# Final gated-update phase: reordering of TensorE transposes for the next pair's layernorm, and trimmed signatures of two VectorE helpers

A Trainium2 kernel in raw Bass, reviewed for correctness before it was run.

## The reference

~~~python
import numpy as np
import jax
import jax.numpy as jnp
def _softmax(x, axis=-1):
    return jax.nn.softmax(x, axis=axis)
def _gelu(x):
    return jax.nn.gelu(x, approximate=True)
def _silu(x):
    return jax.nn.silu(x)
def _sigmoid(x):
    return jax.nn.sigmoid(x)
def _layernorm(x, axis=-1, eps=1e-05):
    m = jnp.mean(x, axis=axis, keepdims=True)
    v = jnp.var(x, axis=axis, keepdims=True)
    return (x - m) / jnp.sqrt(v + eps)
def _scatter_add(tgt, idx, src, axis=0):
    return tgt.at[idx].add(src)
def _segment_sum(src, seg, n):
    return jax.ops.segment_sum(src, seg, n)
kernel_name = 'mk_xattn_seq_d2_seqx_r4_8bc5f0'
def setup_inputs(seed: int=0):
    np.random.seed(seed)
    _w = jnp.asarray
    def _rec_inputs():
        import jax
        import jax.numpy as jnp
        _rk = jax.random.key(seed)
        x = -0.0002928 + 1 * jax.random.normal(jax.random.fold_in(_rk, 1), (16, 112, 256), jnp.float32)
        _lenS = 112 - jax.random.randint(jax.random.fold_in(_rk, 7), (16,), 0, max(1, 112 // 4) + 1, jnp.int32)
        _lenS2 = 375 - jax.random.randint(jax.random.fold_in(_rk, 8), (16,), 0, max(1, 375 // 4) + 1, jnp.int32)
        _ctx_768P = jax.random.normal(jax.random.fold_in(_rk, 11), (16, 16, 192), jnp.float32)
        _ctx_768c = jax.random.dirichlet(jax.random.fold_in(_rk, 511), 0.3 * jnp.ones((16,), jnp.float32), (16, 375))
        _ctx_768t = jnp.einsum('bsk,bkd->bsd', _ctx_768c, _ctx_768P)
        _ctx_768t = _ctx_768t * jax.lax.rsqrt(jnp.mean(jnp.square(_ctx_768t)) + 1e-12) * 0.953939
        ctx_768 = -0.00055796 + 0.999787 * (_ctx_768t + 0.3 * jax.random.normal(jax.random.fold_in(_rk, 611), (16, 375, 192), jnp.float32))
        return (x, ctx_768)
    x, ctx_768 = _rec_inputs()
    def _L0_xattn_setup():
        import jax, jax.numpy as jnp
        import numpy as np
        DEPTH = 4
        DIM = 256
        HEADS = 16
        DIM_HEAD = 64
        INNER = HEADS * DIM_HEAD
        MLP = 1024
        CTX = 192
        SCALE = DIM_HEAD ** (-0.5)
        EPS = 1e-05
        def _ln(x, g, b):
            mu = jnp.mean(x, axis=-1, keepdims=True)
            var = jnp.mean(jnp.square(x - mu), axis=-1, keepdims=True)
            return (x - mu) * jax.lax.rsqrt(var + EPS) * g + b
        def _heads(t):
            b, n, _ = t.shape
            return t.reshape(b, n, HEADS, DIM_HEAD).transpose(0, 2, 1, 3)
        def _mha(q, k, v):
            attn = jax.nn.softmax(jnp.einsum('bhqd,bhkd->bhqk', q, k) * SCALE, axis=-1)
            out = jnp.einsum('bhqk,bhkd->bhqd', attn, v)
            b, h, n, d = out.shape
            return out.transpose(0, 2, 1, 3).reshape(b, n, h * d)
        key = jax.random.key(seed)
        ks = jax.random.split(key, 12)
        def rn(k, shape, s=0.02):
            return jax.random.normal(k, shape, jnp.float32) * s
        return {'x': jax.random.normal(ks[0], (2, 512, DIM), jnp.float32), 'context': jax.random.normal(ks[1], (2, 256, CTX), jnp.float32), 'ln1_g': jnp.ones((DEPTH, DIM), jnp.float32), 'ln1_b': jnp.zeros((DEPTH, DIM), jnp.float32), 'w_qkv': rn(ks[2], (DEPTH, DIM, 3 * INNER)), 'w_sa_o': rn(ks[3], (DEPTH, INNER, DIM)), 'b_sa_o': jnp.zeros((DEPTH, DIM), jnp.float32), 'ln2_g': jnp.ones((DEPTH, DIM), jnp.float32), 'ln2_b': jnp.zeros((DEPTH, DIM), jnp.float32), 'w_q': rn(ks[4], (DEPTH, DIM, INNER)), 'w_kv': rn(ks[5], (DEPTH, CTX, 2 * INNER)), 'w_ca_o': rn(ks[6], (DEPTH, INNER, DIM)), 'b_ca_o': jnp.zeros((DEPTH, DIM), jnp.float32), 'ln3_g': jnp.ones((DEPTH, DIM), jnp.float32), 'ln3_b': jnp.zeros((DEPTH, DIM), jnp.float32), 'w_ff1': rn(ks[7], (DEPTH, DIM, MLP)), 'b_ff1': jnp.zeros((DEPTH, MLP), jnp.float32), 'w_ff2': rn(ks[8], (DEPTH, MLP, DIM)), 'b_ff2': jnp.zeros((DEPTH, DIM), jnp.float32)}
    _L0_xattn_all = _L0_xattn_setup()
    _L0_xattn_in = {k: v for k, v in _L0_xattn_all.items() if k in ('ln1_g', 'ln1_b', 'w_qkv', 'w_sa_o', 'b_sa_o', 'ln2_g', 'ln2_b', 'w_q', 'w_kv', 'w_ca_o', 'b_ca_o', 'ln3_g', 'ln3_b', 'w_ff1', 'b_ff1', 'w_ff2', 'b_ff2')}
    del _L0_xattn_all
    def _L1_xattn_setup():
        import jax, jax.numpy as jnp
        import numpy as np
        LN_EPS = 1e-05
        def _ln(x, g, b):
            m = jnp.mean(x, axis=-1, keepdims=True)
            v = jnp.mean((x - m) ** 2, axis=-1, keepdims=True)
            return (x - m) / jnp.sqrt(v + LN_EPS) * g + b
        key = jax.random.key(seed)
        ks = jax.random.split(key, 8)
        B, N, S, D, T = (16, 64, 512, 256, 192)
        def xavier(k, shape):
            fan_in, fan_out = shape
            lim = (6.0 / (fan_in + fan_out)) ** 0.5
            return jax.random.uniform(k, shape, minval=-lim, maxval=lim, dtype=jnp.float32)
        return {'prev_states': jax.random.normal(ks[0], (B, N, D), dtype=jnp.float32), 'input_tokens': jax.random.normal(ks[1], (B, S, T), dtype=jnp.float32), 'W_proj': xavier(ks[2], (T, D)), 'b_proj': jnp.zeros((D,), jnp.float32), 'g_state': jnp.ones((D,), jnp.float32), 'beta_state': jnp.zeros((D,), jnp.float32), 'g_input': jnp.ones((D,), jnp.float32), 'beta_input': jnp.zeros((D,), jnp.float32), 'g_out': jnp.ones((D,), jnp.float32), 'beta_out': jnp.zeros((D,), jnp.float32), 'W_u': xavier(ks[3], (2 * D, D)), 'b_u': jnp.full((D,), -1.0, jnp.float32), 'W_r': xavier(ks[4], (2 * D, D)), 'b_r': jnp.zeros((D,), jnp.float32), 'W_n': xavier(ks[5], (2 * D, D)), 'b_n': jnp.zeros((D,), jnp.float32)}
    _L1_xattn_all = _L1_xattn_setup()
    _L1_xattn_in = {k: v for k, v in _L1_xattn_all.items() if k in ('W_proj', 'b_proj', 'g_state', 'beta_state', 'g_input', 'beta_input', 'g_out', 'beta_out', 'W_u', 'b_u', 'W_r', 'b_r', 'W_n', 'b_n')}
    del _L1_xattn_all
    return {'x': x, 'ctx_768': ctx_768, 'L0_xattn_ln1_g': _L0_xattn_in['ln1_g'], 'L0_xattn_ln1_b': _L0_xattn_in['ln1_b'], 'L0_xattn_w_qkv': _L0_xattn_in['w_qkv'], 'L0_xattn_w_sa_o': _L0_xattn_in['w_sa_o'], 'L0_xattn_b_sa_o': _L0_xattn_in['b_sa_o'], 'L0_xattn_ln2_g': _L0_xattn_in['ln2_g'], 'L0_xattn_ln2_b': _L0_xattn_in['ln2_b'], 'L0_xattn_w_q': _L0_xattn_in['w_q'], 'L0_xattn_w_kv': _L0_xattn_in['w_kv'], 'L0_xattn_w_ca_o': _L0_xattn_in['w_ca_o'], 'L0_xattn_b_ca_o': _L0_xattn_in['b_ca_o'], 'L0_xattn_ln3_g': _L0_xattn_in['ln3_g'], 'L0_xattn_ln3_b': _L0_xattn_in['ln3_b'], 'L0_xattn_w_ff1': _L0_xattn_in['w_ff1'], 'L0_xattn_b_ff1': _L0_xattn_in['b_ff1'], 'L0_xattn_w_ff2': _L0_xattn_in['w_ff2'], 'L0_xattn_b_ff2': _L0_xattn_in['b_ff2'], 'L1_xattn_W_proj': _L1_xattn_in['W_proj'], 'L1_xattn_b_proj': _L1_xattn_in['b_proj'], 'L1_xattn_g_state': _L1_xattn_in['g_state'], 'L1_xattn_beta_state': _L1_xattn_in['beta_state'], 'L1_xattn_g_input': _L1_xattn_in['g_input'], 'L1_xattn_beta_input': _L1_xattn_in['beta_input'], 'L1_xattn_g_out': _L1_xattn_in['g_out'], 'L1_xattn_beta_out': _L1_xattn_in['beta_out'], 'L1_xattn_W_u': _L1_xattn_in['W_u'], 'L1_xattn_b_u': _L1_xattn_in['b_u'], 'L1_xattn_W_r': _L1_xattn_in['W_r'], 'L1_xattn_b_r': _L1_xattn_in['b_r'], 'L1_xattn_W_n': _L1_xattn_in['W_n'], 'L1_xattn_b_n': _L1_xattn_in['b_n']}
def reference(x, ctx_768, L0_xattn_ln1_g, L0_xattn_ln1_b, L0_xattn_w_qkv, L0_xattn_w_sa_o, L0_xattn_b_sa_o, L0_xattn_ln2_g, L0_xattn_ln2_b, L0_xattn_w_q, L0_xattn_w_kv, L0_xattn_w_ca_o, L0_xattn_b_ca_o, L0_xattn_ln3_g, L0_xattn_ln3_b, L0_xattn_w_ff1, L0_xattn_b_ff1, L0_xattn_w_ff2, L0_xattn_b_ff2, L1_xattn_W_proj, L1_xattn_b_proj, L1_xattn_g_state, L1_xattn_beta_state, L1_xattn_g_input, L1_xattn_beta_input, L1_xattn_g_out, L1_xattn_beta_out, L1_xattn_W_u, L1_xattn_b_u, L1_xattn_W_r, L1_xattn_b_r, L1_xattn_W_n, L1_xattn_b_n):
    import jax
    import jax.numpy as jnp
    def _L0_xattn_ref(x, context, ln1_g, ln1_b, w_qkv, w_sa_o, b_sa_o, ln2_g, ln2_b, w_q, w_kv, w_ca_o, b_ca_o, ln3_g, ln3_b, w_ff1, b_ff1, w_ff2, b_ff2):
        import jax, jax.numpy as jnp
        import numpy as np
        DEPTH = 4
        DIM = 256
        HEADS = 16
        DIM_HEAD = 64
        INNER = HEADS * DIM_HEAD
        MLP = 1024
        CTX = 192
        SCALE = DIM_HEAD ** (-0.5)
        EPS = 1e-05
        def _ln(x, g, b):
            mu = jnp.mean(x, axis=-1, keepdims=True)
            var = jnp.mean(jnp.square(x - mu), axis=-1, keepdims=True)
            return (x - mu) * jax.lax.rsqrt(var + EPS) * g + b
        def _heads(t):
            b, n, _ = t.shape
            return t.reshape(b, n, HEADS, DIM_HEAD).transpose(0, 2, 1, 3)
        def _mha(q, k, v):
            attn = jax.nn.softmax(jnp.einsum('bhqd,bhkd->bhqk', q, k) * SCALE, axis=-1)
            out = jnp.einsum('bhqk,bhkd->bhqd', attn, v)
            b, h, n, d = out.shape
            return out.transpose(0, 2, 1, 3).reshape(b, n, h * d)
        for i in range(DEPTH):
            h = _ln(x, ln1_g[i], ln1_b[i])
            qkv = h @ w_qkv[i]
            q, k, v = jnp.split(qkv, 3, axis=-1)
            sa = _mha(_heads(q), _heads(k), _heads(v)) @ w_sa_o[i] + b_sa_o[i]
            x = sa + x
            h = _ln(x, ln2_g[i], ln2_b[i])
            q = h @ w_q[i]
            kv = context @ w_kv[i]
            k, v = jnp.split(kv, 2, axis=-1)
            ca = _mha(_heads(q), _heads(k), _heads(v)) @ w_ca_o[i] + b_ca_o[i]
            x = ca + x
            h = _ln(x, ln3_g[i], ln3_b[i])
            ff = jax.nn.gelu(h @ w_ff1[i] + b_ff1[i], approximate=False) @ w_ff2[i] + b_ff2[i]
            x = ff + x
        return x
    def _L1_xattn_ref(prev_states, input_tokens, W_proj, b_proj, g_state, beta_state, g_input, beta_input, g_out, beta_out, W_u, b_u, W_r, b_r, W_n, b_n):
        import jax, jax.numpy as jnp
        import numpy as np
        LN_EPS = 1e-05
        def _ln(x, g, b):
            m = jnp.mean(x, axis=-1, keepdims=True)
            v = jnp.mean((x - m) ** 2, axis=-1, keepdims=True)
            return (x - m) / jnp.sqrt(v + LN_EPS) * g + b
        D = prev_states.shape[-1]
        tok = input_tokens @ W_proj + b_proj
        scores = jnp.einsum('bnd,bsd->bns', prev_states, tok) / jnp.sqrt(jnp.float32(D))
        attn = jax.nn.softmax(scores, axis=-1)
        routed = jnp.einsum('bns,bsd->bnd', attn, tok)
        ps_n = _ln(prev_states, g_state, beta_state)
        in_n = _ln(routed, g_input, beta_input)
        concat = jnp.concatenate([ps_n, in_n], axis=-1)
        u = jax.nn.sigmoid(concat @ W_u + b_u)
        r = jax.nn.sigmoid(concat @ W_r + b_r)
        reset_in = jnp.concatenate([r * ps_n, in_n], axis=-1)
        cand = jnp.tanh(reset_in @ W_n + b_n)
        new_state = (1.0 - u) * prev_states + u * cand
        return _ln(new_state, g_out, beta_out)
    x = _L0_xattn_ref(x, ctx_768, L0_xattn_ln1_g, L0_xattn_ln1_b, L0_xattn_w_qkv, L0_xattn_w_sa_o, L0_xattn_b_sa_o, L0_xattn_ln2_g, L0_xattn_ln2_b, L0_xattn_w_q, L0_xattn_w_kv, L0_xattn_w_ca_o, L0_xattn_b_ca_o, L0_xattn_ln3_g, L0_xattn_ln3_b, L0_xattn_w_ff1, L0_xattn_b_ff1, L0_xattn_w_ff2, L0_xattn_b_ff2)
    x = _L1_xattn_ref(x, ctx_768, L1_xattn_W_proj, L1_xattn_b_proj, L1_xattn_g_state, L1_xattn_beta_state, L1_xattn_g_input, L1_xattn_beta_input, L1_xattn_g_out, L1_xattn_beta_out, L1_xattn_W_u, L1_xattn_b_u, L1_xattn_W_r, L1_xattn_b_r, L1_xattn_W_n, L1_xattn_b_n)
    return x
_drawn_inputs = setup_inputs
def setup_inputs(seed=0):
    import zlib
    import numpy as np
    out = dict(_drawn_inputs(seed))
    spreads = {'L0_xattn_ln1_g': (1.0, 0.6),
     'L0_xattn_ln1_b': (0.0, 0.1),
     'L0_xattn_b_sa_o': (0.0, 0.1),
     'L0_xattn_ln2_g': (1.0, 0.6),
     'L0_xattn_ln2_b': (0.0, 0.8),
     'L0_xattn_b_ca_o': (0.0, 0.1),
     'L0_xattn_ln3_g': (1.0, 0.2),
     'L0_xattn_ln3_b': (0.0, 0.37),
     'L0_xattn_b_ff1': (0.0, 0.1),
     'L0_xattn_b_ff2': (0.0, 0.1),
     'L1_xattn_b_proj': (0.0, 0.1),
     'L1_xattn_g_state': (1.0, 0.2),
     'L1_xattn_beta_state': (0.0, 0.295),
     'L1_xattn_g_input': (1.0, 0.2),
     'L1_xattn_beta_input': (0.0, 0.1),
     'L1_xattn_g_out': (1.0, 0.2),
     'L1_xattn_beta_out': (0.0, 0.1),
     'L1_xattn_b_u': (-1.0, 0.2),
     'L1_xattn_b_r': (0.0, 0.8),
     'L1_xattn_b_n': (0.0, 0.1)}
    factors = {'L0_xattn_w_q': 8.0}
    for name, (base, spread) in spreads.items():
        noise = np.random.default_rng([zlib.crc32(name.encode()), seed]).standard_normal(out[name].shape)
        drawn = base * np.exp(spread * noise) if base else spread * noise
        out[name] = jnp.asarray(drawn.astype(out[name].dtype))
    for name, factor in factors.items():
        out[name] = (out[name] * factor).astype(out[name].dtype)
    return out
~~~

## The kernel before

This version passed the check below.

Parts that the change does not touch are left out, as marked.

~~~python
import concourse.bass as bass
from concourse import mybir
from contextlib import ExitStack
INPUTS = ['x', 'ctx_768',
          'L0_xattn_ln1_g', 'L0_xattn_ln1_b', 'L0_xattn_w_qkv', 'L0_xattn_w_sa_o', 'L0_xattn_b_sa_o',
          'L0_xattn_ln2_g', 'L0_xattn_ln2_b', 'L0_xattn_w_q', 'L0_xattn_w_kv', 'L0_xattn_w_ca_o', 'L0_xattn_b_ca_o',
          'L0_xattn_ln3_g', 'L0_xattn_ln3_b', 'L0_xattn_w_ff1', 'L0_xattn_b_ff1', 'L0_xattn_w_ff2', 'L0_xattn_b_ff2',
          'L1_xattn_W_proj', 'L1_xattn_b_proj', 'L1_xattn_g_state', 'L1_xattn_beta_state',
          'L1_xattn_g_input', 'L1_xattn_beta_input', 'L1_xattn_g_out', 'L1_xattn_beta_out',
          'L1_xattn_W_u', 'L1_xattn_b_u', 'L1_xattn_W_r', 'L1_xattn_b_r', 'L1_xattn_W_n', 'L1_xattn_b_n']
def xattn_stack_kernel(nc, x, ctx_768, ln1_g, ln1_b, w_qkv, w_sa_o, b_sa_o, ln2_g, ln2_b, w_q, w_kv, w_ca_o, b_ca_o,
                       ln3_g, ln3_b, w_ff1, b_ff1, w_ff2, b_ff2, W_proj, b_proj, g_state, beta_state,
                       g_input, beta_input, g_out, beta_out, W_u, b_u, W_r, b_r, W_n, b_n, out):
    f32 = mybir.dt.float32
    f32r = mybir.dt.float32r
    ALU = mybir.AluOpType
    ACT = mybir.ActivationFunctionType
    AX = mybir.AxisListType
    ds = bass.ds
    B, T, D = x.shape
    S, C = ctx_768.shape[1:]
    L = w_qkv.shape[0]
    INNER = w_q.shape[2]
    DH = 64
    H = INNER // DH
    HP = H // 2
    SP = S + S % 2
    KT = 3
    KC = S // KT
    CL = C - 128
    PAIRS = B // 2
    T2 = 2 * T
    BLK = 1024
    SLOTS = 4
    ROUNDS = B // 4
    SCALE = DH ** -0.5
    SCALE_OUT = float(D) ** -0.5
    EPS = 1e-5
    PHASES = 3
    SA_J, CA_J, FF_J, L1_J = 18, 38, 4, 12
    ctx = ExitStack()
    with ctx:
        def sb(name, shape, dt=f32):
            return ctx.enter_context(nc.sbuf_tensor(name, shape, dt))
        def sem(name):
            return ctx.enter_context(nc.semaphore(name))
        X = sb("X", [T, B, D])
        WH = sb("WH", [128, 8 * BLK], f32r)
        WL = sb("WL", [128, 8 * BLK], f32r)
# ... lines 50 to 62 left out
        V = sb("V", [128, 2, KT * INNER])
# ... lines 64 to 67 left out
        CT = sb("CT", [128, 2, 3, SP], f32r)
        P = sb("P", [T, 2, 4 * T])
        PT = sb("PT", [128, 2, 4 * T])
# ... lines 71 to 76 left out
        O = sb("O", [128, 2, 8 * DH])
# ... lines 78 to 82 left out
        OB = sb("OB", [T, L * PHASES, D])
        hcols = sb("hcols", [128, 4])
        LNV = 2 * L + 2
        FF_V = 6 * LNV
# ... lines 87 to 106 left out
        GO = O[0:T, 0, :].rearrange("p (v d) -> p v d", v=2)
        BP = O[0:KC, 1, 0:D]
# ... lines 109 to 112 left out
        def bank(name):
            return ctx.enter_context(nc.psum_tensor(name, [128, 512], f32))
        PJ = [bank(f"proj{i}") for i in range(2)]
        SC = [bank(f"scores{i}") for i in range(2)]
        TR = [bank(f"probsT{i}") for i in range(2)]
        OA = [bank(f"attn{i}") for i in range(2)]
        ctx_banks = [(SC[0], TR[0]), (SC[1], TR[1]), (OA[0], PJ[0]), (OA[1], PJ[1])]
        ctxT = nc.dram_tensor("ctxT_scratch", (B, 128, 3 * SP), f32).ap()
# ... lines 121 to 153 left out
        PRIME = 1
# ... lines 155 to 177 left out
        SA_BLOCKS = [(2, rows_of(w_qkv, 0, INNER, BLK)), (4, rows_of(w_qkv, 0, 2 * INNER, BLK)),
# ... lines 179 to 181 left out
        CA_BLOCKS = [(0, rows_of(w_q, 0, 0, BLK)), (1, rows_of(w_q, 1, 0, BLK)),
# ... lines 183 to 185 left out
        FF_BLOCKS = [(0, rows_of(w_ff1, 0, 0, BLK)), (1, rows_of(w_ff1, 1, 0, BLK)),
# ... lines 187 to 191 left out
        PER_LAYER = len(SA_BLOCKS) + len(CA_BLOCKS) + len(FF_BLOCKS)
        SHARED = {"sa": (2, 3, 4, 5), "ca": (14, 15), "ff": (18, 19)}
        LOW_BY_POOL = (2,)
        LAYER_BLOCKS = SA_BLOCKS + CA_BLOCKS + FF_BLOCKS
# ... lines 196 to 280 left out
        def _(pool):
# ... lines 282 to 305 left out
            def layer_blocks(blocks, lay, powers):
                pool.wait_ge(ln_rstd, powers)
                for n in blocks:
                    for s, v in last_use(n, lay):
                        pool.wait_ge(s, PRIME + v)
                    split_block(n, LAYER_BLOCKS[n][0], BLK, loads(n, lay), highs(n, lay),
                                split_until(n - 1, lay))
            def power(event, src, dst, ready, done, per=1):
                pool.wait_ge(ready, event)
                nc.gpsimd.tensor_tensor(dst, src, mhalf[0:T, 0:2], ALU.pow).then_inc(done, 1)
            power(1, vare[:, :], rstd[:, :], ln_var, ln_rstd)
            with pool.Fori(0, L) as lay:
# ... lines 318 to 324 left out
                with pool.Fori(0, PAIRS) as pair:
                    pool.wait_ge(w_split[7 % SLOTS], split_until(7, lay))
                    pool.wait_ge(ln_rstd, lay * (PHASES * PAIRS) + pair + 1)
                    power(lay * (PHASES * PAIRS) + pair + 2, vare[:, :], rstd[:, :], ln_var, ln_rstd)
                layer_blocks(range(8, 14), lay, lay * (PHASES * PAIRS) + PAIRS + 1)
                with pool.Fori(0, PAIRS) as pair:
                    pool.wait_ge(w_split[13 % SLOTS], split_until(13, lay))
                    it = lay * PAIRS + pair
                    pool.wait_ge(ca["qz_done"], PRIME + it * (8 * HP))
                    pool.wait_ge(ln_rstd, lay * (PHASES * PAIRS) + PAIRS + pair + 1)
                    power(lay * (PHASES * PAIRS) + PAIRS + pair + 2, vare[:, :], rstd[:, :], ln_var, ln_rstd)
                    pool.wait_ge(ln_rstd, lay * (PHASES * PAIRS) + PAIRS + pair + 2)
                    for hp in range(2 * HP):
                        b, h2 = hp // HP, hp % HP
# ... lines 339 to 356 left out
                with pool.Fori(0, PAIRS) as pair:
                    pool.wait_ge(ca["qz_done"], PRIME + (lay + 1) * (PAIRS * 8 * HP))
                    pool.wait_ge(ln_rstd, lay * (PHASES * PAIRS) + 2 * PAIRS + pair + 1)
                    power(lay * (PHASES * PAIRS) + 2 * PAIRS + pair + 2, vare[:, :], rstd[:, :], ln_var, ln_rstd)
            high = L * PER_LAYER * 2
            for m, (blk, cn, src) in enumerate(L1_BLOCKS):
                if m == 0:
                    pool.wait_ge(ln_rstd, L * (PHASES * PAIRS) + 1)
                    pool.wait_ge(ca["y_ready"], PRIME + L * PAIRS * 2)
                if m == 1:
# ... lines 367 to 369 left out
            with pool.Fori(0, PAIRS) as pair:
                pool.wait_ge(w_split[4 % SLOTS], split_until(4, L))
                pool.wait_ge(ln_rstd, L * (PHASES * PAIRS) + pair + 1)
                power(L * (PHASES * PAIRS) + pair + 2, vare[:, :], rstd[:, :], ln_var, ln_rstd)
                pool.wait_ge(ln_rstd, L * (PHASES * PAIRS) + pair + 2)
                power(pair * 2 + 1, vare[:, :], rstd[:, :], l1["var"], l1["rstd"])
                pool.wait_ge(l1["rstd"], pair * 2 + 1)
                power(pair * 2 + 2, vare[:, :], rstd[:, :], l1["var"], l1["rstd"])
        @block.tensor
        def _(pe):
# ... lines 380 to 383 left out
            def turn(o, src, n):
                return nc.tensor.transpose(o, src, ident[0:n, 0:n])
            def ln_turn(banks, event, pj=None, j=0):
                for b in range(2):
                    if pj:
                        pj(j + b)
                    pe.wait_ge(ln_xn, event * 2 + b + 1)
                    turn(banks[b][:, 0:T], xn[:, b, 0:128], T)
                    turn(banks[b][:, T:T2], xn[:, b, 128:256], T).then_inc(ln_turned, 1)
            def wait_block(n, lay):
                pe.wait_ge(w_split[n % SLOTS], split_until(n, lay))
# ... lines 395 to 411 left out
            with pe.Fori(0, L) as lay:
                git0 = lay * (PHASES * PAIRS)
                with pe.Fori(0, PAIRS) as pair:
# ... lines 415 to 417 left out
                    for i in range(2):
# ... lines 419 to 421 left out
                        pe.wait_ge(ca["pt_done"][i], PRIME + lay * (PAIRS * H))
                        pe.wait_ge(ca["o_done"][i], PRIME + lay * (PAIRS * 2))
                    it = lay * PAIRS + pair
                    pb = it * (SA_J // 2)
# ... lines 426 to 460 left out
                    def turn_out(i, j):
                        o = pj(j)
                        pe.wait_ge(sa["o_done"][i % 2], PRIME + it * 2 + i // 2 + 1)
                        for c in range(4):
                            last = turn(o[:, c * T:(c + 1) * T], O[0:T, i % 2, c * 128:(c + 1) * 128], T)
# ... lines 466 to 472 left out
                    for s in range(2, 11):
# ... lines 474 to 485 left out
                        if 0 <= g < 8:
                            i = g // 2
                            pe.wait_ge(sa["pt_done"][g % 2], PRIME + it * 4 + g // 2 + 1)
                            if g % 2 == 0:
                                pe.wait_ge(sa["o_done"][i % 2], PRIME + it * 2 + i // 2)
                            if g % 4 == 0:
                                pj_out(8 + 2 * (g // 4))
# ... lines 493 to 516 left out
                with pe.Fori(0, PAIRS) as pair:
                    for i in range(2):
                        pe.wait_ge(sa["pj_done"][i], PRIME + (lay + 1) * (PAIRS * SA_J // 2))
                        pe.wait_ge(sa["pt_done"][i], PRIME + (lay + 1) * (PAIRS * 4))
                        pe.wait_ge(sa["y_done"][i], PRIME + (lay + 1) * PAIRS)
                        pe.wait_ge(sa["o_done"][i], PRIME + (lay + 1) * (PAIRS * 2))
                        wait_block(8 + i, lay)
                    pe.wait_ge(sa["exp_done"], PRIME + (lay + 1) * (PAIRS * 8))
# ... lines 525 to 557 left out
                    def turn_out(i):
                        o = pj(CA_JOBS[("ot", i)])
                        pe.wait_ge(ca["o_done"][i % 2], PRIME + it * 2 + i // 2 + 1)
                        for c in range(4):
                            last = turn(o[:, c * T:(c + 1) * T], O[0:T, i % 2, c * 128:(c + 1) * 128], T)
# ... lines 563 to 592 left out
                    def attend(h):
                        i, b = h // 8, h // H
                        pe.wait_ge(ca["pt_done"][h % 2], PRIME + it * H + h // 2 + 1)
                        if h % 8 == 0:
                            pe.wait_ge(ca["o_done"][i % 2], PRIME + it * 2 + i // 2)
                        if h % H == 0:
                            pj_out(CA_JOBS[("v", b, 4)])
                            pj_out(CA_JOBS[("v", b, 5)])
                        oc = (h % 8) * DH
                        for t in range(KT):
# ... lines 603 to 607 left out
                    for job in CA_ORDER:
# ... lines 609 to 618 left out
                        elif job[0] == "ln":
                            ln_turn([PJ[CA_JOBS[job] % 2], PJ[(CA_JOBS[job] + 1) % 2]], git0 + PAIRS + pair + 1,
                                    pj, CA_JOBS[job])
                        elif job[0] == "ot":
                            turn_out(job[1])
                        elif job[0] == "y":
# ... lines 625 to 633 left out
                with pe.Fori(0, PAIRS) as pair:
# ... lines 635 to 644 left out
                    for q in range(4):
                        o = pj(q)
                        for a in range(2):
                            for k in range(2):
                                w = wcol(k, (2 * q + a) * 128, 128)
                                last = three(o[:, a * T2:(a + 1) * T2], WH[:, w], WL[:, w], hTh[:, k, :], hTl[:, k, :],
                                             k == 0, k == 1)
                        last.then_inc(ff["f_ready"], 1)
                    ln_turn([SC[0], SC[1]], git0 + 2 * PAIRS + pair + 1)
                    for i in range(2):
                        wait_block(18 + i, lay)
# ... lines 656 to 671 left out
            with pe.Fori(0, PAIRS) as pair:
# ... lines 673 to 680 left out
                for b in range(2):
                    for k in range(2):
                        last = turn(o[:, k * T2 + b * T:k * T2 + (b + 1) * T], xs[:, b, k * 128:(k + 1) * 128], T)
                last.then_inc(l1["x_ready"], 1)
                for b in range(2):
                    pe.wait_ge(ctx_in[b], PRIME + 16 * (pair + L * PAIRS))
                    for m in range(2):
# ... lines 688 to 691 left out
                        nc.tensor.matmul(o[:, 0:SP], WL[:, wl], CT[:, b, 2, :], start=False, stop=True) \
                            .then_inc(l1["tok_ready"], 1)
                pe.wait_ge(ln_low, L * (PHASES * PAIRS) + pair + 1)
                def tokens(b):
                    for n, ts in enumerate(((0, 1), (2,))):
# ... lines 697 to 712 left out
                for b in range(2):
                    pe.wait_ge(l1["exp_done"], pair * 2 + b + 1)
                    pe.wait_ge(l1["pt_done"][b], PRIME + pair)
                    for t in range(KT):
                        last = turn(TR[b][0:KC, t * T:(t + 1) * T], P[:, b, t * KC:(t + 1) * KC], T)
                    last.then_inc(l1["t_ready"], 1)
                pj_out(7)
# ... lines 720 to 724 left out
                    for t in range(KT):
                        last = nc.tensor.matmul(OA[b][0:T, 0:D], PT[0:KC, b, t * T:(t + 1) * T], tok[b][:, t, :],
                                                start=t == 0, stop=t == KT - 1)
                    last.then_inc(l1["o_ready"], 1)
                    if b == 0:
                        o_r = pj(9)
                o_u = pj(10)
                def gate_half(o, blk, m, h, l, rows):
                    for k in range(2):
                        w = wcol(blk, (rows + k) * D + m * 128, 128)
                        last = three(o[:, m * T2:(m + 1) * T2], WH[:, w], WL[:, w], h[:, k, :], l[:, k, :],
                                     rows == 0 and k == 0, rows == 2 and k == 1)
                    return last
                r_banks, u_banks = (o_r, SC[0]), (o_u, SC[1])
                for m in range(2):
                    gate_half(r_banks[m], 4, m, hTh, hTl, 0)
                wait_block(3, L)
                for m in range(2):
                    gate_half(u_banks[m], 2, m, hTh, hTl, 0)
                for b in range(2):
                    pe.wait_ge(l1["norm"], pair * 2 + b + 1)
                    for k in range(2):
                        last = turn(TR[b][:, k * T:(k + 1) * T], routed[:, b, k * 128:(k + 1) * 128], T)
                    last.then_inc(l1["in_ready"], 1)
                pe.wait_ge(l1["in_low"], pair + 1)
                for banks, blk in ((r_banks, 4), (u_banks, 2)):
                    for m in range(2):
                        last = gate_half(banks[m], blk, m, inTh, inTl, 2)
                    last.then_inc(l1["g_ready"], 1)
                ln_turn([TR[b][:, T2:2 * T2] for b in range(2)], L * (PHASES * PAIRS) + pair + 1)
                o = pj(11)
                wait_block(4, L)
                pe.wait_ge(l1["rp_split"], pair + 1)
                for m in range(2):
                    gate_half(o, 6, m, rph, rpl, 0)
                    last = gate_half(o, 6, m, inTh, inTl, 2)
                last.then_inc(l1["g_ready"], 1)
                pe.wait_ge(l1["ns_done"], pair + 1)
                for b in range(2):
                    for k in range(2):
                        last = turn(OA[b][0:T, k * 128:(k + 1) * 128], nsT[:, k, b * T:(b + 1) * T], 128)
                    last.then_inc(l1["out_ready"], 1)
        @block.scalar
        def _(act):
            def copy(o, i):
                return nc.scalar.activation(o, i, ACT.Copy)
            def affine_done(pj_done, base, j):
                for n in (j, j + 1):
                    act.wait_ge(pj_done[n % 2], PRIME + base + n // 2 + 1)
            def batch(i, u):
                return i * (-4) + (B - 4 + u)
            def load_raw(i, u):
                act.dma_start(craw[u], ctx_768[ds(batch(i, u), 1), :, :].rearrange("o (t p) c -> p (o t) c", p=KC)) \
                    .then_inc(ctx_raw_in[u], 16)
# ... lines 779 to 805 left out
            with act.Fori(0, L) as lay:
                nc.scalar.activation(warm[:, :], mhalf[:, 0:1], ACT.Exp)
                split_high(SHARED["sa"], lay)
                with act.Fori(0, PAIRS) as pair:
                    it = lay * PAIRS + pair
                    pb = it * (SA_J // 2)
                    for hp in range(HP):
                        act.wait_ge(sa["qk_ready"], it * 8 + hp + 1)
                        o = PJ[hp % 2]
                        nc.scalar.activation(qT[:, hp, :], o[:, 0:T2], ACT.Copy, scale=-SCALE)
                        copy(kz[0:64, hp, 0, :], o[0:64, T2:2 * T2])
                        copy(kz[64:128, hp, 1, :], o[64:128, T2:2 * T2]).then_inc(sa["pj_done"][hp % 2], 1)
                    def out_high(i, j):
                        act.wait_ge(sa["ot_ready"], it * 4 + i + 1)
# ... lines 820 to 844 left out
                with act.Fori(0, PAIRS) as pair:
                    it = lay * PAIRS + pair
                    for q in range(4):
                        act.wait_ge(ca["q_ready"], PRIME + it * 4 + q + 1)
                        nc.scalar.activation(qT[:, 2 * q:2 * q + 2, :].rearrange("p a t -> p (a t)"),
                                             PJ[q % 2][:, 0:2 * T2], ACT.Copy, scale=-SCALE) \
                            .then_inc(ca["pj_done"][q % 2], 1)
                    for job in CA_ORDER:
                        if job[0] == "k":
                            hp = job[1]
                            b = hp // HP
                            act.wait_ge(ca["k_ready"][b], PRIME + it * HP + hp % HP + 1)
                            copy(Kh[:, hp % 2, :], PJ[CA_JOBS[job] % 2][:, 0:SP]).then_inc(ca["k_high"], 1)
                        elif job[0] == "ln":
                            affine_done(ca["pj_done"], it * (CA_J // 2), CA_JOBS[job])
                            copy(hTh[:, :, :], hTf[:, :, :]).then_inc(ln_high, 1)
                        elif job[0] == "ot":
                            i = job[1]
                            act.wait_ge(ca["ot_ready"], it * 4 + i + 1)
                            copy(OTh[:, 4 * i:4 * i + 4, :].rearrange("p c t -> p (c t)"),
                                 PJ[CA_JOBS[job] % 2][:, 0:4 * T]).then_inc(ca["ot_high"], 1)
                        elif job[0] == "s":
                            h = job[1]
# ... lines 868 to 871 left out
                        elif job[0] == "t":
                            h = job[1]
                            act.wait_ge(ca["t_ready"], it * (2 * H) + h + 1)
                            copy(PT[0:KC, h % 2, 0:KT * T], TR[h % 2][0:KC, 0:KT * T]).then_inc(ca["pt_done"][h % 2], 1)
                nc.scalar.activation(warm[:, :], mhalf[:, 0:1], ACT.Gelu)
                split_high(SHARED["ff"], lay)
                with act.Fori(0, PAIRS) as pair:
                    it = lay * PAIRS + pair
                    for q in range(4):
                        act.wait_ge(ff["f_ready"], PRIME + it * 4 + q + 1)
                        for a in range(2):
                            f = 2 * q + a
                            last = nc.scalar.activation(Gf[:, f, :], PJ[q % 2][:, a * T2:(a + 1) * T2], ACT.Gelu,
                                                        bias=pcol[:, ds(FF_V + lay * 8 + f, 1)])
                        last.then_inc(ff["pj_done"][q % 2], 1)
# ... lines 887 to 889 left out
            with act.Fori(0, PAIRS) as pair:
# ... lines 891 to 893 left out
                act.wait_ge(l1["x_ready"], pair + 1)
                copy(xT[:, :, :].rearrange("p k t -> p (k t)"), PJ[0][:, 0:2 * T2]).then_inc(l1["pj_done"][0], 1)
                for j in range(1, 5):
                    b, m = (j - 1) // 2, (j - 1) % 2
# ... lines 898 to 904 left out
                for b in range(2):
                    act.wait_ge(l1["t_ready"], pair * 2 + b + 1)
                    copy(PT[0:KC, b, 0:KT * T], TR[b][0:KC, 0:KT * T]).then_inc(l1["pt_done"][b], 1)
                act.wait_ge(l1["in_done"], 2 * (pair + 1))
                copy(inTh, inT).then_inc(l1["in_high"], 1)
                for n, (dst, j, c0) in enumerate(((rT, 9, 2), (uT, 10, 0))):
                    act.wait_ge(l1["g_ready"], pair * 3 + n + 1)
                    for m, bank in enumerate((PJ[j % 2], SC[n])):
                        last = nc.scalar.activation(dst[:, m, :], bank[:, m * T2:(m + 1) * T2], ACT.Tanh,
                                                    bias=hcols[:, c0 + m:c0 + m + 1], scale=0.5)
                    last.then_inc(l1["pj_done"][j % 2], 1)
# ... lines 916 to 918 left out
                for m in range(2):
                    last = nc.scalar.activation(cT[:, m, :], PJ[1][:, m * T2:(m + 1) * T2], ACT.Tanh,
                                                bias=cols[:, 10 + m:11 + m])
                last.then_inc(l1["pj_done"][1], 1)
        @block.vector
        def _(dve):
# ... lines 925 to 932 left out
            def ln_norm(nxt, var_value):
                dve.wait_ge(ln_rstd, var_value)
                for b in range(2):
                    nc.vector.tensor_scalar(xn[:, b, :], X[:, ds(2 * nxt + b, 1), :].rearrange("p o d -> p (o d)"),
                                            mv[:, b, 0:1], rstd[:, b:b + 1], ALU.subtract, ALU.mult).then_inc(ln_xn, 1)
            def ln_affine_to(gcol, banks, done, event):
                for b in range(2):
                    dve.wait_ge(ln_turned, event * 2 + b + 1)
                    for k in range(2):
                        ins = nc.vector.tensor_scalar(hTf[:, k, b * T:(b + 1) * T], banks[b][:, k * T:(k + 1) * T],
                                                      pcol[:, ds(gcol + k, 1)], pcol[:, ds(gcol + LNV + k, 1)],
                                                      ALU.mult, ALU.add)
                    ins.then_inc(done[b], 1)
            def split_low(blocks, lay):
                for n in blocks:
                    c = wcol(LAYER_BLOCKS[n][0], 0, BLK)
                    dve.wait_ge(w_high, highs(n, lay))
                    nc.vector.tensor_tensor(WL[:, c], stage[:, n % SLOTS, :], WH[:, c].bitcast(f32), ALU.subtract) \
                        .then_inc(w_split[n % SLOTS], 1)
            def ln_low_part(event):
                dve.wait_ge(ln_high, event + 1)
                nc.vector.tensor_tensor(hTl[:, :, :], hTf[:, :, :], hTh[:, :, :].bitcast(f32), ALU.subtract) \
                    .then_inc(ln_low, 1)
            def least(h, src, n):
                return nc.vector.tensor_reduce(nb[:, h % 2, 0:n], src, AX.X, ALU.min)
            def negmax(step, h, src, n, scale):
                step(nc.vector.reduce_max(mx[:, h % 2, 0:n], src, AX.X))
                return nc.vector.tensor_scalar(nb[:, h % 2, 0:n], mx[:, h % 2, 0:n], -scale, None, ALU.mult)
            def normalise(step, i, s, base_step, done):
                step(nc.vector.reciprocal(rinv[:, i % 2, :], rs[:, i // 2, 8 * (i % 2):8 * (i % 2) + 8]))
                nc.vector.tensor_tensor(O[0:T, i % 2, :].rearrange("p (h d) -> p h d", h=8),
                                        OA[i % 2][0:T, :].rearrange("p (h d) -> p h d", h=8),
                                        rinv[:, i % 2, :].unsqueeze(2).broadcast_to([T, 8, DH]),
                                        ALU.mult).then_inc(done, 1)
            def out_low(i, bk, s, pj_done):
                nc.vector.tensor_tensor(OTl[:, 4 * i:4 * i + 4, :].rearrange("p c t -> p (c t)"),
                                        PJ[bk][:, 0:4 * T],
                                        OTh[:, 4 * i:4 * i + 4, :].rearrange("p c t -> p (c t)").bitcast(f32),
                                        ALU.subtract).then_inc(pj_done[bk], 1)
            def residual(step, bt, y, slot, read, added):
                xb = X[:, ds(bt, 1), :].rearrange("p o d -> p (o d)")
                nc.vector.tensor_tensor(xb, y[0:T, 0:D], xb, ALU.add).then_inc(read, 1)
                dve.wait_ge(read, PRIME + added)
                step(nc.vector.tensor_tensor(xb, xb, OB[:, ds(slot, 1), :].rearrange("p o d -> p (o d)"), ALU.add))
            dve.wait_ge(consts_set, 4)
            dve.wait_ge(params_in, 16 * PARAM_DMAS)
            dve.wait_ge(params_turned, 1)
            nc.vector.tensor_copy(pcol[:, :], OA[0][:, 0:128]).then_inc(first_step, 1)
            dve.wait_ge(first_step, 1)
            nc.vector.tensor_scalar(hcols[:, :], cols[:, 6:10], 0.5, None, ALU.mult)
            step = Steps(dve, first_step, 1, 2)
            ln_stats(step, 0)
            step.close()
            ln_norm(0, 1)
            ln_affine_to(0, PJ, [first_affine, first_affine], 0)
            ln_low_part(0)
            with dve.Fori(0, ROUNDS) as i:
                for u, c in enumerate(ctx_slots):
                    dve.wait_ge(ctx_high, 4 * i + u + 1)
# ... lines 992 to 994 left out
            with dve.Fori(0, L) as lay:
                split_low([n for n in SHARED["sa"] if n not in LOW_BY_POOL], lay)
                with dve.Fori(0, PAIRS) as pair:
                    it = lay * PAIRS + pair
                    event = lay * (PHASES * PAIRS) + pair + 1
                    nxt = (pair + 1) % PAIRS
                    gcol = 2 * lay + (pair + 1) // PAIRS * (2 * LNV)
# ... lines 1002 to 1006 left out
                    ln_stats(step, nxt)
                    ln_norm(nxt, event + 1)
                    for s in range(2):
                        sa_negmax(s)
                    for n in range(4):
                        j = 8 + n
                        dve.wait_ge(sa["v_ready"], PRIME + it * 4 + n + 1)
                        nc.vector.tensor_copy(V[0:T, n // 2, (n % 2) * 512:(n % 2) * 512 + 512], PJ[j % 2][0:T, :]) \
                            .then_inc(sa["pj_done"][j % 2], 1)
                    for s in range(2, 11):
                        if s < 8:
                            sa_negmax(s)
                        g = s - 2
                        if 0 <= g < 8:
                            dve.wait_ge(sa["t_ready"], it * 8 + g + 1)
                            nc.vector.tensor_copy(PT[0:T, g % 2, :], TR[g % 2][0:T, 0:4 * T]) \
                                .then_inc(sa["pt_done"][g % 2], 1)
                        if s == 2:
                            ln_affine_to(gcol, PJ, sa["pj_done"], event)
                        if s == 4:
                            ln_low_part(event)
                        for at, i, j in ((6, 0, 14), (8, 1, 15), (10, 2, 16)):
                            if s == at:
                                dve.wait_ge(sa["ot_high"], it * 4 + i + 1)
                                out_low(i, j % 2, s, sa["pj_done"])
                        if s in (4, 6, 8, 10):
                            i = (s - 4) // 2
                            dve.wait_ge(sa["o_ready"], it * 4 + i + 1)
                            normalise(step, i, s, 0, sa["o_done"][i % 2])
                    dve.wait_ge(sa["ot_high"], it * 4 + 4)
                    out_low(3, 1, 0, sa["pj_done"])
                    for b in range(2):
                        dve.wait_ge(sa["y_ready"], PRIME + it * 2 + b + 1)
                        residual(step, 2 * pair + b, SC[b], lay * PHASES, sa["y_done"][b], it + 1)
                    step.close()
                split_low(SHARED["ca"], lay)
                with dve.Fori(0, PAIRS) as pair:
                    it = lay * PAIRS + pair
                    event = lay * (PHASES * PAIRS) + PAIRS + pair + 1
                    nxt = (pair + 1) % PAIRS
                    gcol = 2 * LNV + 2 * lay + (pair + 1) // PAIRS * (2 * LNV)
                    step = Steps(dve, ca["dve_step"], it * CA_STEPS_DVE, CA_STEPS_DVE)
                    ln_stats(step, nxt)
                    ln_norm(nxt, event + 1)
                    for job in CA_ORDER:
                        bk = CA_JOBS.get(job, 0) % 2
                        if job[0] == "v":
                            b, n = job[1], job[2]
                            dve.wait_ge(ca["v_ready"], PRIME + it * 12 + 6 * b + n + 1)
                            vc = (n // 2) * INNER + (n % 2) * 512
                            nc.vector.tensor_copy(V[0:KC, b, vc:vc + 512], PJ[bk][0:KC, :]).then_inc(ca["pj_done"][bk], 1)
                        elif job[0] == "k":
                            hp = job[1]
                            dve.wait_ge(ca["k_high"], it * (2 * HP) + hp + 1)
                            nc.vector.tensor_tensor(Kl[:, hp % 2, :], PJ[bk][:, 0:SP], Kh[:, hp % 2, :].bitcast(f32),
                                                    ALU.subtract).then_inc(ca["pj_done"][bk], 1)
                        elif job[0] == "s":
                            h = job[1]
                            dve.wait_ge(ca["s_ready"], it * (2 * H) + h + 1)
                            least(h, SC[h % 2][0:T, 0:S], 1).then_inc(ca["nb_ready"], 1)
                        elif job[0] == "ln":
                            b0 = CA_JOBS[job] % 2
                            ln_affine_to(gcol, (PJ[b0], PJ[1 - b0]), (ca["pj_done"][b0], ca["pj_done"][1 - b0]), event)
                        elif job[0] == "lnlow":
                            ln_low_part(event)
                        elif job[0] == "pv" and job[1] % 8 == 7:
                            i = job[1] // 8
                            dve.wait_ge(ca["o_ready"], it * 4 + i + 1)
                            normalise(step, i, 0, 0, ca["o_done"][i % 2])
                        elif job[0] == "otlow":
                            dve.wait_ge(ca["ot_high"], it * 4 + job[1] + 1)
                            out_low(job[1], CA_JOBS[("ot", job[1])] % 2, 0, ca["pj_done"])
                        elif job[0] == "y" and job[2][-1] == HP - 1:
                            dve.wait_ge(ca["y_ready"], PRIME + it * 2 + job[1] + 1)
                            residual(step, 2 * pair + job[1], SC[job[1]], lay * PHASES + 1, ca["y_done"][job[1]], it + 1)
                    step.close()
                split_low(SHARED["ff"], lay)
                with dve.Fori(0, PAIRS) as pair:
                    it = lay * PAIRS + pair
                    event = lay * (PHASES * PAIRS) + 2 * PAIRS + pair + 1
                    nxt = (pair + 1) % PAIRS
                    gcol = 4 * LNV + 2 * lay - (pair + 1) // PAIRS * (4 * LNV - 2)
                    step = Steps(dve, ff["dve_step"], it * FF_STEPS, FF_STEPS)
                    ln_stats(step, nxt)
                    for q in range(4):
                        dve.wait_ge(ff["pj_done"][q % 2], PRIME + it * (FF_J // 2) + q // 2 + 1)
                        step(nc.vector.tensor_copy(Gh[:, 2 * q:2 * q + 2, :], Gf[:, 2 * q:2 * q + 2, :]))
                        nc.vector.tensor_tensor(Gl[:, 2 * q:2 * q + 2, :], Gf[:, 2 * q:2 * q + 2, :],
                                                Gh[:, 2 * q:2 * q + 2, :].bitcast(f32), ALU.subtract).then_inc(ff["g_split"], 1)
                        if q == 0:
                            ln_norm(nxt, event + 1)
                    ln_affine_to(gcol, SC, (ff["ln_done"], ff["ln_done"]), event)
                    ln_low_part(event)
                    for b in range(2):
                        dve.wait_ge(ff["y_ready"], PRIME + it * 2 + b + 1)
                        residual(step, 2 * pair + b, OA[b], lay * PHASES + 2, ff["y_done"][b], it + 1)
                    step.close()
            with dve.Fori(0, PAIRS) as pair:
                event = L * (PHASES * PAIRS) + pair + 1
                step = Steps(dve, l1["dve_step"], pair * L1_STEPS, L1_STEPS)
                dve.wait_ge(l1["vectors_in"], 48)
# ... lines 1108 to 1131 left out
                for b in range(2):
                    dve.wait_ge(l1["in_ready"], pair * 2 + b + 1)
                    for k in range(2):
                        ins = nc.vector.tensor_scalar(inT[:, k, b * T:(b + 1) * T], TR[b][:, k * T:(k + 1) * T],
                                                      cols[:, k:k + 1], cols[:, 2 + k:3 + k], ALU.mult, ALU.add)
                    ins.then_inc(l1["in_done"], 1)
# ... lines 1138 to 1146 left out
                step(nc.vector.tensor_scalar(uT, uT, 0.5, 0.5, ALU.mult, ALU.add))
                ln_affine_to(2 * L, [TR[b][:, T2:2 * T2] for b in range(2)], (l1["ln_done"], l1["ln_done"]), event)
                ln_low_part(event)
                dve.wait_ge(l1["pj_done"][1], PRIME + pb + 11 // 2 + 1)
# ... lines 1151 to 1168 left out
def _ca_order():
    order = [("k", 0), ("v", 0, 0), ("v", 0, 1), ("k", 1), ("s", 0), ("s", 1)] + [("v", 0, n) for n in range(2, 6)]
    for s in range(2, 35):
# ... lines 1172 to 1179 left out
        if 4 <= s < 10:
            order.append(("v", 1, s - 4))
        order += {12: [("ot", 0)], 13: [("otlow", 0)], 20: [("ot", 1)], 21: [("otlow", 1)], 22: [("ln",)],
                  24: [("lnlow",)], 28: [("ot", 2)], 29: [("otlow", 2)], 32: [("y", 0, (0, 1))]}.get(s, [])
    return order + [("y", 0, (2, 3)), ("ot", 3), ("otlow", 3), ("y", 0, (4, 5, 6, 7)), ("y", 1, (0, 1, 2, 3)),
                    ("y", 1, (4, 5, 6, 7))]
def _ca_jobs(order):
    at, n = {}, 4
    for job in order:
        if job[0] in ("v", "k", "ot"):
            at[job] = n
            n += 1
# ... lines 1192 to 1196 left out
CA_ORDER = _ca_order()
CA_JOBS = _ca_jobs(CA_ORDER)
SA_STEPS, CA_STEPS_DVE, FF_STEPS, L1_STEPS = 8, 8, 8, 26
PARAM_DMAS = 1 + 6 + 2 + 1 + 6 + 3
def kernel(**inputs):
# ... lines 1202 to 1206 left out
    for name in INPUTS:
        a = np.ascontiguousarray(inputs[name])
        arrays[name] = a
        args.append(nc.dram_tensor(name, a.shape, mybir.dt.from_np(a.dtype), kind="ExternalInput").ap())
    shape = inputs['x'].shape
    args.append(nc.dram_tensor("out", shape, mybir.dt.float32, kind="ExternalOutput").ap())
# ... lines 1213 to 1216 left out
~~~

## The change

The last phase transposes the already normalised `xn` of the next pair into the free columns 224 to 447 of the two `TR` banks. The change issues these transposes right after the transposes of `routed`, so that TensorE has work while VectorE and ScalarE prepare `inT`, `inTh` and `inTl` for the second half of the gates. It also drops arguments of `normalise` and `out_low` that their bodies never used.

~~~diff
--- before.py
+++ after.py
@@ -745,14 +745,14 @@
                     pe.wait_ge(l1["norm"], pair * 2 + b + 1)
                     for k in range(2):
                         last = turn(TR[b][:, k * T:(k + 1) * T], routed[:, b, k * 128:(k + 1) * 128], T)
                     last.then_inc(l1["in_ready"], 1)
+                ln_turn([TR[b][:, T2:2 * T2] for b in range(2)], L * (PHASES * PAIRS) + pair + 1)
                 pe.wait_ge(l1["in_low"], pair + 1)
                 for banks, blk in ((r_banks, 4), (u_banks, 2)):
                     for m in range(2):
                         last = gate_half(banks[m], blk, m, inTh, inTl, 2)
                     last.then_inc(l1["g_ready"], 1)
-                ln_turn([TR[b][:, T2:2 * T2] for b in range(2)], L * (PHASES * PAIRS) + pair + 1)
                 o = pj(11)
                 wait_block(4, L)
                 pe.wait_ge(l1["rp_split"], pair + 1)
                 for m in range(2):
@@ -957,15 +957,15 @@
                 return nc.vector.tensor_reduce(nb[:, h % 2, 0:n], src, AX.X, ALU.min)
             def negmax(step, h, src, n, scale):
                 step(nc.vector.reduce_max(mx[:, h % 2, 0:n], src, AX.X))
                 return nc.vector.tensor_scalar(nb[:, h % 2, 0:n], mx[:, h % 2, 0:n], -scale, None, ALU.mult)
-            def normalise(step, i, s, base_step, done):
+            def normalise(step, i, done):
                 step(nc.vector.reciprocal(rinv[:, i % 2, :], rs[:, i // 2, 8 * (i % 2):8 * (i % 2) + 8]))
                 nc.vector.tensor_tensor(O[0:T, i % 2, :].rearrange("p (h d) -> p h d", h=8),
                                         OA[i % 2][0:T, :].rearrange("p (h d) -> p h d", h=8),
                                         rinv[:, i % 2, :].unsqueeze(2).broadcast_to([T, 8, DH]),
                                         ALU.mult).then_inc(done, 1)
-            def out_low(i, bk, s, pj_done):
+            def out_low(i, bk, pj_done):
                 nc.vector.tensor_tensor(OTl[:, 4 * i:4 * i + 4, :].rearrange("p c t -> p (c t)"),
                                         PJ[bk][:, 0:4 * T],
                                         OTh[:, 4 * i:4 * i + 4, :].rearrange("p c t -> p (c t)").bitcast(f32),
                                         ALU.subtract).then_inc(pj_done[bk], 1)
@@ -1027,15 +1027,15 @@
                             ln_low_part(event)
                         for at, i, j in ((6, 0, 14), (8, 1, 15), (10, 2, 16)):
                             if s == at:
                                 dve.wait_ge(sa["ot_high"], it * 4 + i + 1)
-                                out_low(i, j % 2, s, sa["pj_done"])
+                                out_low(i, j % 2, sa["pj_done"])
                         if s in (4, 6, 8, 10):
                             i = (s - 4) // 2
                             dve.wait_ge(sa["o_ready"], it * 4 + i + 1)
-                            normalise(step, i, s, 0, sa["o_done"][i % 2])
+                            normalise(step, i, sa["o_done"][i % 2])
                     dve.wait_ge(sa["ot_high"], it * 4 + 4)
-                    out_low(3, 1, 0, sa["pj_done"])
+                    out_low(3, 1, sa["pj_done"])
                     for b in range(2):
                         dve.wait_ge(sa["y_ready"], PRIME + it * 2 + b + 1)
                         residual(step, 2 * pair + b, SC[b], lay * PHASES, sa["y_done"][b], it + 1)
                     step.close()
@@ -1071,12 +1071,12 @@
                             ln_low_part(event)
                         elif job[0] == "pv" and job[1] % 8 == 7:
                             i = job[1] // 8
                             dve.wait_ge(ca["o_ready"], it * 4 + i + 1)
-                            normalise(step, i, 0, 0, ca["o_done"][i % 2])
+                            normalise(step, i, ca["o_done"][i % 2])
                         elif job[0] == "otlow":
                             dve.wait_ge(ca["ot_high"], it * 4 + job[1] + 1)
-                            out_low(job[1], CA_JOBS[("ot", job[1])] % 2, 0, ca["pj_done"])
+                            out_low(job[1], CA_JOBS[("ot", job[1])] % 2, ca["pj_done"])
                         elif job[0] == "y" and job[2][-1] == HP - 1:
                             dve.wait_ge(ca["y_ready"], PRIME + it * 2 + job[1] + 1)
                             residual(step, 2 * pair + job[1], SC[job[1]], lay * PHASES + 1, ca["y_done"][job[1]], it + 1)
                     step.close()
~~~

## The check

The check is the build for the chip, then a run in the instruction-level simulator with its race detector on. The run must end, and the outputs must be finite and agree with the reference within bounds. The ways it can end:

A. it passes
B. a data race: two accesses to the same memory (SBUF, PSUM or DRAM) that nothing orders, a PSUM bank conflict among them
C. a semaphore race: a wait that different increments can meet, or an increment or clear that is not ordered with a wait and can change what the wait sees
D. deadlock or hang: instructions wait on each other for ever, whether the build finds the cycle, the simulator stops, or the run times out
E. NaN or inf turns up in an output or on the way
F. wrong values: finite, but they differ from the reference by more than the check allows
G. a read of memory that was never written or still holds another tile's data, or an access out of bounds
H. the build refuses the kernel: no space, an operand or instruction that the hardware rules do not allow, or a check of the builder such as low-precision accumulation
I. the chip stops the program with an error

## The review, before the run

**Signature cleanup.** `normalise(step, i, done)` and `out_low(i, bk, pj_done)` no longer take arguments that their bodies never read. All visible calls are updated: `out_low` twice in self-attention and once in cross-attention, `normalise` once in each. The loop variables `s`, `at`, `i`, `j` keep their uses. A stale call in an omitted line would be a build error, but the last phase has no 8-head `O` or `OTl` for these helpers to fill. Safe.

**The moved `ln_turn`: values and bounds.** With T=112, T2=224, it writes `TR[b][:, 224:448]`, inside a 512-column bank. The `routed` transposes write columns 0:224. The bytes are disjoint and transposes do not accumulate, so no value is overwritten.

**Semaphore counts.** `ln_turn` still makes two increments of `ln_turned` per trip, at the same event `L*(PHASES*PAIRS)+pair+1`. `ln_affine_to` waits for `event*2+b+1`, which still matches. Raising `ln_turned` earlier harms no visible wait.

**Deadlock.** TensorE now waits for `ln_xn` before it raises `g_ready`, so `ln_norm` on VectorE must not lie behind a `g_ready` consumer. Its call is in omitted lines, but Pool fixes the order. Pool does `power(... ln_var, ln_rstd)` into `rstd` and then `power(pair * 2 + 1, ... l1["var"], l1["rstd"])` into the same `rstd`. `ln_norm` reads `rstd`, so in a race-free predecessor it must run before `l1["var"]` releases the second power, hence before `l1["norm"]`. TensorE has already waited for `l1["norm"]`, so the `ln_xn` waits are met and nothing hangs.

**PSUM bank ordering of `TR[0]` and `TR[1]`.** That same fact makes the new place doubtful. TensorE transposes `routed` into `TR[b][:, 0:224]` and raises `in_ready`. VectorE waits for `in_ready` and reads those columns: `nc.vector.tensor_scalar(inT[:, k, ...], TR[b][:, k * T:(k + 1) * T], ...)`, two reads per bank, then raises `in_done`.

In the old order `pe.wait_ge(l1["in_low"], pair + 1)` stood before `ln_turn`. `in_low` follows `inTl`, which needs `inTh`, which ScalarE makes only after `act.wait_ge(l1["in_done"], 2 * (pair + 1))`. So all four VectorE reads had finished before TensorE wrote either bank again.

In the new order the only waits between the last `in_ready` and the `ln_turn` writes are those on `ln_xn`, already satisfied. `l1["norm"]` at `pair*2+2` does not help, since VectorE raises it before it reads `TR`. Nothing orders TensorE's write to `TR[b]` 224:448 after VectorE's read of `TR[b]` 0:224.

For pair 0 the sequence is: `in_ready`=2, TensorE goes straight on to two transposes into `TR[0]` and two into `TR[1]`, while VectorE has four PSUM reads of 112 columns over the same banks. VectorE cannot start on `TR[1]` before `in_ready`=2, so real overlap is likely, on every trip. Both sides span all 128 partitions, so no quadrant separates them.

The Trainium skill's PSUM page says that two engines on one bank and quadrant at once collide even at disjoint columns, a TensorE write against a VectorE read included. The hazard goes by bank, not by byte.

**Other uses.** `xn` is rewritten only by a later `ln_norm`, after `ln_affine_to` has waited for `ln_turned`. Next-trip writes to `TR` follow the existing `ln_low` wait, which comes after VectorE's reads of 224:448. The gate accumulators in `PJ` and `SC` are separate banks and untouched by the move. Numerics are unchanged.

**Least trusted place:** the moved `ln_turn(... TR[b][:, T2:2 * T2] ...)`, now above `pe.wait_ge(l1["in_low"], pair + 1)`.

Chances: A 12%, B 80%, C 1%, D 3%, E 0.5%, F 1%, G 0.5%, H 1%, I 1%.

Forecast: B

## The result

The version failed with a data race.

~~~text
PsumBankConflict: PSUM bank conflict (core 0): DVE READ(probsT0) and the earlier PE WRITE(probsT0) both use PSUM bank 4, partitions 0-31, and nothing orders them: the earlier instruction is PE instruction #29385 and engine DVE is only synchronized with PE instructions through #29381. Two engines may not access one 2048-byte PSUM bank within the same 32-partition quadrant at the same time, reads included and whether or not their bytes overlap (here partitions 0-127 on PE and 0-127 on DVE): the bank is one single-ported RAM per partition and the hardware does not arbitrate. On trn2 the NEFF runs to completion and NRT reports TRAINIUM_NC_ERROR_TYPE_PSUM_COLLISION (NRT_EXEC_COMPLETED_WITH_ERR, code 1004), a colliding read can return corrupted data and a colliding Activation or DVE write is mostly dropped; measured for every pairing of a PE write, an Activation read or write and a DVE read or write in one block, clean across quadrants and across banks. Order the two with a semaphore wait, or put them on different banks. (neuron-cc's scheduler fences such pairs, in a pass concourse does not run; Tile serializes the accesses to each PSUM bank.)
Prior Instruction I-2841 :  PE Matmult out=[dt.float32@probsT0_set+336:[[512, 128], [1, 112]]] in=[dt.float32@ident_set:[[128, 112], [1, 112]], dt.float32@xn_set+128:[[512, 112], [1, 128]]] start_tensor_calc=True stop_tensor_calc=True is_transpose=True tile_size=(128, 128) tile_position=(0, 0)  update:S[ln_turned]++1
Current Instruction I-4820 : DVE TensorScalarPtr wait:S[l1_in_ready]>=R[DVE_tmp_4715] out=[dt.float32@kz_set+1792:[[3584, 128], [1, 112]]] in=[dt.float32@probsT0_set:[[512, 128], [1, 112]], dt.float32@pcol_set+92:[[128, 128], [1, 1]], dt.float32@pcol_set+94:[[128, 128], [1, 1]]] op0=AluOpType.mult reverse0=False op1=AluOpType.add reverse1=False apply_transpose=False is_tensor_scalar_addr=False is_scalar_tensor_tensor=False is_tensor_tensor_scan=False negate_second_output=False 
~~~

## The repair

A later version passed the same check. Against the failing version:

~~~diff
--- before.py
+++ after.py
@@ -740,24 +740,24 @@
                     gate_half(r_banks[m], 4, m, hTh, hTl, 0)
                 wait_block(3, L)
                 for m in range(2):
                     gate_half(u_banks[m], 2, m, hTh, hTl, 0)
                 for b in range(2):
                     pe.wait_ge(l1["norm"], pair * 2 + b + 1)
                     for k in range(2):
                         last = turn(TR[b][:, k * T:(k + 1) * T], routed[:, b, k * 128:(k + 1) * 128], T)
                     last.then_inc(l1["in_ready"], 1)
-                ln_turn([TR[b][:, T2:2 * T2] for b in range(2)], L * (PHASES * PAIRS) + pair + 1)
                 pe.wait_ge(l1["in_low"], pair + 1)
                 for banks, blk in ((r_banks, 4), (u_banks, 2)):
                     for m in range(2):
                         last = gate_half(banks[m], blk, m, inTh, inTl, 2)
                     last.then_inc(l1["g_ready"], 1)
+                ln_turn([TR[b][:, T2:2 * T2] for b in range(2)], L * (PHASES * PAIRS) + pair + 1)
                 o = pj(11)
                 wait_block(4, L)
                 pe.wait_ge(l1["rp_split"], pair + 1)
                 for m in range(2):
                     gate_half(o, 6, m, rph, rpl, 0)
                     last = gate_half(o, 6, m, inTh, inTl, 2)
                 last.then_inc(l1["g_ready"], 1)
                 pe.wait_ge(l1["ns_done"], pair + 1)
                 for b in range(2):
~~~

## Which parts matter

Each of these was run through the same check:

- only the part of the repair at lines 749 to 749 (from `ln_turn([TR[b][:, T2:2 * T2] for b in range(2)], L * (PHASES * PAIRS) `) of the failing version: deadlocked ("DeadlockException: Deadlock detected! / simulate(): machine quiescent with 17 timeline(s) still parked — deadlock: /   core 0 I-2888: parked on DeviceAcquire { device: Engine { engine: PE, component: WAIT_STAGE }, role: OTHER, parts: DeviceParts { mask: 65535, mode: 0 } }")
- only the part of the repair at lines 755 to 755 (from `o = pj(11)`) of the failing version: failed with a data race, as before

## Why

**The fault.** The change moved one line, `ln_turn([TR[b][:, T2:2 * T2] for b in range(2)], ...)`, from behind the gate matmuls to directly behind the `routed` transposes. In doing so it moved the line above `pe.wait_ge(l1["in_low"], pair + 1)`. That wait kept TensorE's writes to the two `TR` banks behind VectorE's reads of the same banks.

**What shares the bank.** With T=112, the `routed` transposes fill columns 0 to 223 of `TR[b]` and `ln_turn` fills columns 224 to 447. The bytes are disjoint, but the bank is the same and both sides span partitions 0 to 127.

**The order in the failing version.** TensorE runs these transposes in a row:

1. `TR[0]`, `routed`, k=0 and k=1. The second raises `in_ready`.
2. `TR[1]`, `routed`, k=0 and k=1. The second raises `in_ready`.
3. `TR[0]`, `xn`, to columns 224 and 336. The second raises `ln_turned`.
4. `TR[1]`, `xn`, likewise.

VectorE waits with `dve.wait_ge(l1["in_ready"], pair * 2 + b + 1)` and then reads `TR[b][:, k * T:(k + 1) * T]`. For b=0 that wait orders it only after step 1.

The message fits. The PE write goes to `probsT0_set+336` from `xn_set+128` with `S[ln_turned]++1`, which is the last transpose of step 3. The DVE read starts at `probsT0_set`, so it is b=0, k=0. The message says DVE is synchronized only through #29381 while the write is #29385. If #29381 is the last transpose of step 1 and only transposes are numbered here, the four that follow end exactly at #29385.

**Why the old place was ordered.** VectorE raises `in_done` after its second read for each b. ScalarE waits for `2 * (pair + 1)` before `copy(inTh, inT).then_inc(l1["in_high"], 1)`. The step from `in_high` to `in_low` is in omitted lines; the name, and the passing runs before the change and after the repair, support it. TensorE behind the `in_low` wait therefore writes only after all four reads.

**The repair.** It is the same move undone, in two halves, and the partial runs separate them.

- Adding the late `ln_turn` while keeping the early one still races as before, so the early line is the fault.
- Deleting the early line alone deadlocks. `ln_affine_to` on VectorE waits for `ln_turned` to reach `event*2+b+1`, and no `ln_turn` is left in the last phase. With L=4, PHASES=3, PAIRS=8, events 0 to 96 give 194 increments (some of those calls are in omitted lines), and the first wait asks for 195. VectorE stops there, ahead of its later work. TensorE still has `pe.wait_ge(l1["ns_done"], pair + 1)` ahead of it, whose increment is in omitted lines. The message shows one instruction parked on acquiring PE's `WAIT_STAGE` and names no semaphore, so where TensorE stops is not shown.

So the deletion removes the race and the insertion keeps the increments. Together they cure the fault, because a real semaphore chain again separates the reads from the writes.

**Unrelated.** The new signatures of `normalise` and `out_low` stay in the passing version.

**Not settled.** The message reports one conflict, on `TR[0]`, so whether `TR[1]` would also be reported is not shown. Whether an earlier place would work with a direct `pe.wait_ge(l1["in_done"], 2 * (pair + 1))` was not run.

## On a chip

Yes, it could do harm: the Trainium skill's PSUM page reports measurements on trn2 in which a TensorE write and a VectorE read on one bank and quadrant raise `PSUM_COLLISION` even at disjoint columns, with status 1004 and mostly wrong data in the colliding read. Here that read produces `inT`, which feeds all three gate products. That the two accesses overlap in time on a chip is not shown; the code merely leaves them unordered.

## The review in hindsight

The forecast was right and named the line, the bank and the pair of engines. Two steps decided it. The first asked what the passed-over wait had been ordering and followed it back: "`in_low` follows `inTl`, which needs `inTh`, which ScalarE makes only after `act.wait_ge(l1["in_done"], 2 * (pair + 1))`." The second did not stop at "The bytes are disjoint" but went on to "The hazard goes by bank, not by byte."

The check that `l1["norm"]` cannot stand in for the lost wait, because VectorE raises it before it reads `TR`, closed another way out.

The low chance for a deadlock is consistent with the run: the reported earlier instruction carries `S[ln_turned]++1`, so TensorE had got past the `ln_xn` wait for b=0. The run ended in a race report, so it does not test the rest of that argument. No real flaw stands out.

## What to carry to other kernels

When an instruction is moved up past a wait, list everything that the wait ordered, including reads by other engines that the moved instruction does not depend on by data. For PSUM, make that list by bank and 32-partition quadrant: free columns of a bank and quadrant that another engine is still reading are not free to write. A wait that says a producer is ready to hand over does not say that its consumer has finished reading.
